# A change to a kernel

A Trainium2 kernel in raw Bass. Each change is traced through the code before it is run; then its result is given, and at the end why.

## The inputs

From the reference program:

~~~python
kernel_name = 'mk_sandwich_d1_jaxref_r8_e04fa8'
_drawn_inputs = setup_inputs
def setup_inputs(seed: int=0):
    np.random.seed(seed)
    _w = jnp.asarray
    def _L0_attn_setup():
        import jax, jax.numpy as jnp
        import numpy as np
        DIM = 256
        HIDDEN = 256
        HEADS = 4
        HD = HIDDEN // HEADS
        EPS = 1e-06
        BATCH = 4
        SEQ = 256
        key = jax.random.key(seed)
        k0, k1, k2, k3 = jax.random.split(key, 4)
        s = 0.02
        x = jax.random.normal(k0, (BATCH, SEQ, DIM), dtype=jnp.float32)
        W_in = jax.random.normal(k1, (HIDDEN, DIM), dtype=jnp.float32) * s
        W_gate = jax.random.normal(k2, (4 * HIDDEN, HIDDEN), dtype=jnp.float32) * s
        b_gate = jnp.zeros((4 * HIDDEN,), dtype=jnp.float32)
        rms_w = jnp.ones((HD,), dtype=jnp.float32)
        W_out = jax.random.normal(k3, (DIM, HIDDEN), dtype=jnp.float32) * s
        return {'x': x, 'W_in': W_in, 'W_gate': W_gate, 'b_gate': b_gate, 'rms_w': rms_w, 'W_out': W_out}
    _L0_attn_in = _L0_attn_setup()
    def _L0_ffn_setup():
        import jax, jax.numpy as jnp
        import numpy as np
        ALPHA = 1.702
        LIMIT = 7.0
        TOP_K = 4
        B, S, H = (1, 128, 256)
        E, D = (16, 256)
        key = jax.random.key(seed)
        ks = jax.random.split(key, 7)
        s = 0.02
        return {'hidden_states': jax.random.normal(ks[0], (B, S, H), dtype=jnp.float32), 'router_weight': jax.random.normal(ks[1], (E, H), dtype=jnp.float32) * s, 'router_bias': jax.random.normal(ks[2], (E,), dtype=jnp.float32) * s, 'gate_up_proj': jax.random.normal(ks[3], (E, H, 2 * D), dtype=jnp.float32) * s, 'gate_up_proj_bias': jax.random.normal(ks[4], (E, 2 * D), dtype=jnp.float32) * s, 'down_proj': jax.random.normal(ks[5], (E, D, H), dtype=jnp.float32) * s, 'down_proj_bias': jax.random.normal(ks[6], (E, H), dtype=jnp.float32) * s}
    _L0_ffn_in = _L0_ffn_setup()
    _d = {'L0_attn_x': _L0_attn_in['x'], 'L0_attn_W_in': _L0_attn_in['W_in'], 'L0_attn_W_gate': _L0_attn_in['W_gate'], 'L0_attn_b_gate': _L0_attn_in['b_gate'], 'L0_attn_rms_w': _L0_attn_in['rms_w'], 'L0_attn_W_out': _L0_attn_in['W_out'], 'L0_ffn_router_weight': _L0_ffn_in['router_weight'], 'L0_ffn_router_bias': _L0_ffn_in['router_bias'], 'L0_ffn_gate_up_proj': _L0_ffn_in['gate_up_proj'], 'L0_ffn_gate_up_proj_bias': _L0_ffn_in['gate_up_proj_bias'], 'L0_ffn_down_proj': _L0_ffn_in['down_proj'], 'L0_ffn_down_proj_bias': _L0_ffn_in['down_proj_bias']}
    _x0 = _d['L0_attn_x']
    _d['L0_attn_x'] = jax.random.normal(jax.random.fold_in(jax.random.key(seed), 1), (16, 256, 256), dtype=_x0.dtype)
    del _x0
    return _d
def setup_inputs(seed=0):
    import zlib
    import numpy as np
    out = dict(_drawn_inputs(seed))
    spreads = {'L0_attn_b_gate': (0.0, 0.1), 'L0_attn_rms_w': (1.0, 0.2)}
    factors = {}
    for name, (base, spread) in spreads.items():
        noise = np.random.default_rng([zlib.crc32(name.encode()), seed]).standard_normal(out[name].shape)
        drawn = base * np.exp(spread * noise) if base else spread * noise
        out[name] = jnp.asarray(drawn.astype(out[name].dtype))
    for name, factor in factors.items():
        out[name] = (out[name] * factor).astype(out[name].dtype)
    return out
~~~

## The kernel

This version passes the check below. Parts that the changes do not touch are left out, as marked.

~~~python
# ... lines 1 to 6 stand in the diff
TOKENS = BATCH * SEQ
HEADS, HD = 4, 64
PAIRS = 2
KT = DIM // P
BLK = 512
BT = BLK // P
NBLK = TOKENS // BLK
NTILE = TOKENS // P
GATES = 4 * DIM
CHUNKS = GATES // P
E, TOPK, FF = 16, 4, 256
ROW = DIM + 2 * E
REGION = TOKENS + P
# ... lines 20 to 30 stand in the diff
PART = 1024
PARTS_GU, PARTS_DN = E * KT * 2 * FF // PART, E * KT * DIM // PART
PARTS = PARTS_GU + PARTS_DN
LATE = 6
AHEAD = 3
EARLY_SPLIT = 8
X_BITS, A_BITS = 11, 9
PER_TURN = 96
C_IDENT, C_HALF, C_IOTA, C_BASE, C_DEST, C_SEL = 0, 128, 130, 146, 162, 178
# ... lines 40 to 47 stand in the diff
    c = np.zeros((P, C_LEN), np.float32)
    p = np.arange(P)
    c[:, C_IDENT:C_IDENT + P] = np.eye(P)
    c[:, C_HALF:C_HALF + 2] = (p[:, None] // HD) == np.arange(2)
    c[:, C_IOTA:C_IOTA + E] = np.arange(E)
    c[:, C_BASE:C_BASE + E] = np.arange(E) * REGION
    c[:, C_DEST:C_DEST + BT * TOPK] = (TOPK * (P * np.arange(BT)[None, :, None] + p[:, None, None])
                                       + np.arange(TOPK)).reshape(P, -1)
    for j in range(BT):
        for q in range(PAIRS):
            for half in range(2):
                lo = C_SEL + (j * PAIRS + q) * P + half * HD
# ... lines 60 to 67 stand in the diff
    for e in range(E):
        for part in range(3):
            b[32 * part + e, B_PICK + e * P:B_PICK + (e + 1) * P] = 1.0
    return c, b
class Link:
    def __init__(self, eng, sem):
        self.eng, self.sem, self.n, self.turn = eng, sem, 0, 0
    def __call__(self, ins, apart=False):
        ins.then_inc(self.sem, 1)
        self.n += 1
        self.eng.wait_ge(self.sem, self.n + self.turn)
        if apart:
            self.eng.nop(nofuse=True)
    def send(self, ins):
        ins.then_inc(self.sem, 1)
        self.n += 1
        return self.n + self.turn
    def wait(self, count):
        self.eng.wait_ge(self.sem, count)
    def start(self, i, per):
        self.turn, self.per, self.first = i * per, per, self.n
    def stop(self, turns):
        assert self.n - self.first == self.per, (self.n - self.first, self.per)
        self.n, self.turn = self.first + self.per * turns, 0
def build(nc, x, w_in, w_gate, b_gate, rms_w, w_out, w_router, b_router, w_gu, b_gu, w_dn, b_dn,
          cst, cstb, out):
    f32, bf16, f16 = mybir.dt.float32, mybir.dt.bfloat16, mybir.dt.float16
    i32, u32 = mybir.dt.int32, mybir.dt.uint32
# ... lines 96 to 98 left out
    ds = bass.ds
    ctx = ExitStack()
    with ctx:
        def sb(name, shape, dt=f32):
            return ctx.enter_context(nc.sbuf_tensor(name, shape, dt))
# ... lines 104 to 110 stand in the diff
        KB = sb("KB", [P, B_LEN], bf16)
        Wd = sb("Wd", [P, NTILE, E])
        bias_gu = sb("bias_gu", [P, 2 * FF], bf16)
        Bdn = sb("Bdn", [E, DIM])
        tab_row = sb("tab_row", [1, TILES], i32)
        tab_e = sb("tab_e", [1, TILES], i32)
        tab_pad = sb("tab_pad", [1, E], i32)
        small = sb("small", [P, 1024])
        arena = sb("arena", [P, 11552])
        PS = ctx.enter_context(nc.psum_tensor("PS", [P, 8, 512], f32))
        W16 = W[:, :].bitcast(f16)
        KBf = W[:, 0:B_LEN]
        ident = K[:, C_IDENT:C_IDENT + P]
        triB, oneB = KB[:, B_TRI:B_TRI + P], KB[:, B_ONE:B_ONE + P]
        at = [0]
        def cut(n, parts=P):
            lo = at[0]
            at[0] += n
            assert at[0] <= 11552
            return arena[0:parts, lo:lo + n]
        WcT = cut(KT * GATES).rearrange("p (k g) -> p k g", k=KT)
        WoT = cut(PAIRS * DIM).rearrange("p (k g) -> p k g", k=PAIRS)
        WrT = cut(KT * E).rearrange("p (k g) -> p k g", k=KT)
        xn = cut(BT * DIM).rearrange("p (j d) -> p j d", j=BT)
        xT = cut(KT * BLK).rearrange("p (k t) -> p k t", k=KT)
        stage = at[0]
        g_o = [cut(PAIRS * BLK).rearrange("p (k t) -> p k t", k=PAIRS) for _ in range(2)]
        cell = [cut(PAIRS * BLK).rearrange("p (k t) -> p k t", k=PAIRS) for _ in range(2)]
        WgT = arena[:, stage:stage + KT * GATES].rearrange("p (k g) -> p k g", k=KT)
        WiT = arena[:, stage + KT * GATES:stage + KT * GATES + KT * DIM].rearrange("p (k g) -> p k g", k=KT)
# ... lines 141 to 143 left out
        bias_src = arena[:, stage - KT * BLK - BT * DIM:stage - KT * BLK - BT * DIM + 2 * FF]
        spread = [arena[:, stage - KT * BLK - BT * DIM + 2 * FF + n * P:
                        stage - KT * BLK - BT * DIM + 2 * FF + (n + 1) * P] for n in range(2)]
        bias_rest = arena[:, stage + 2 * PART:stage + 3 * PART]
# ... lines 148 to 166 stand in the diff
        yz = [cut(BT * DIM).rearrange("p (j d) -> p j d", j=BT) for _ in range(2)]
        zin = [W[:, n * PART:(n + 1) * PART].rearrange("p (k d) -> p k d", k=TOPK) for n in range(ZIN)]
        zs = [W[:, n * PART:(n + 1) * PART].rearrange("p (u k d) -> p u k d", u=2, k=2)
              for n in range(ZIN, ZIN + ZIN // 2)]
        sat = [0]
        def tiny(n, dt=f32, parts=P):
            lo = sat[0]
            sat[0] += n
            assert sat[0] <= 1024
            v = small[0:parts, lo:lo + n]
            return v if dt == f32 else v.bitcast(dt)
        bG = tiny(CHUNKS)
        rmsw = tiny(1)
        bR = tiny(E)
        mv1 = tiny(NTILE * 2).rearrange("p (j s) -> p j s", s=2)
        r1 = tiny(NTILE)
        nv, na, nb_, ny = tiny(NTILE), tiny(NTILE), tiny(NTILE), tiny(NTILE)
        st2 = tiny(BT * 6).rearrange("p (j s) -> p j s", s=6)
        mv2 = tiny(BT * 2).rearrange("p (j s) -> p j s", s=2)
        mv3 = tiny(BT * 2).rearrange("p (j s) -> p j s", s=2)
        mr1 = tiny(NTILE)
        rs = tiny(BT + BT * HEADS)
        r2, mr2, mr3 = tiny(BT), tiny(BT), tiny(BT)
        rT = tiny(P, parts=BT * HEADS)
        top = tiny(BT * 8).rearrange("p (j s) -> p j s", s=8)
        topi = tiny(BT * 8, u32).rearrange("p (j s) -> p j s", s=8)
        logit = tiny(BT * E).rearrange("p (j s) -> p j s", s=E)
        topf = tiny(BT * TOPK).rearrange("p (j s) -> p j s", s=TOPK)
        wexp = tiny(BT * TOPK).rearrange("p (j s) -> p j s", s=TOPK)
        wsum = tiny(BT)
        dest = tiny(BT * TOPK).rearrange("p (j s) -> p j s", s=TOPK)
        slotf = tiny(BT * TOPK).rearrange("p (j s) -> p j s", s=TOPK)
        slot = [tiny(BT * TOPK, i32) for _ in range(2)]
        nt_col, dl_col, end_col = [tiny(1, parts=E) for _ in range(3)]
        cnt_i = tiny(1, i32, parts=E)
        ssq = tiny(PARTS)
# ... lines 203 to 209 stand in the diff
        chosen = sb("chosen", [P, BT, E], bf16)
        before = sb("before", [P, E], bf16)
        mstep = sb("mstep", [P, E])
        ended = xT[0:E, 0, 0:TILES]
        rowf = xT[0:1, 1, 0:TILES]
        s_const, s_w, s_moe, s_gate = sem("s_const"), sem("s_w"), sem("s_moe"), sem("s_gate")
        s_last = sem("s_last")
        s_late, squared, peak_ready, peak_mm = sem("s_late"), sem("squared"), sem("peak_ready"), sem("peak_mm")
        scale_ready, high_done, low_done = sem("scale_ready"), sem("high_done"), sem("low_done")
        s_x = [sem(f"s_x{b}") for b in range(2)]
        bias_zero, bias_in, bias_done = sem("bias_zero"), sem("bias_in"), sem("bias_done")
# ... lines 221 to 233 left out
        rows_sent = [sem(f"rows_sent{b}") for b in range(2)]
        rows_free = sem("rows_free")
        v_link = sem("v_link")
# ... lines 237 to 247 stand in the diff
        zz_ready, zz_free = sem("zz_ready"), sem("zz_free")
        sT_mm, sT_ready = sem("sT_mm"), sem("sT_ready")
        rz_ready, yz_ready, yo_ready = sem("rz_ready"), sem("yz_ready"), sem("yo_ready")
# ... lines 251 to 267 left out
        def experts(eng, first, n):
            _, values = nc.values_load_multi_w_load_instructions(
                tab_e[0:1, ds(first, n)], engines=[eng], min_val=0, max_val=E - 1,
                skip_runtime_bounds_check_because="the table holds counts, capped at the last expert")
            return values
        def tiles(step, name=None):
            known = []
            for j in range(TILES + 3):
                if name and j + 2 >= len(known) and len(known) < TILES:
                    known += experts(name, len(known), min(HELD, TILES - len(known)))
                if name:
                    step(j, known[j] if j < TILES else None, known[j - 3] if j >= 3 else None)
                else:
                    step(j)
        def source(c):
            return W[:, ds((c + AHEAD) * PART, PART)]
        def halves(c, down):
            both = W16[:, ds(c * (2 * PART), 2 * PART)].rearrange("p (e h x) -> p h e x", e=2 if down else 1, h=2)
# ... lines 286 to 289 left out
        def _(sp):
            sp.sem_inc(rows_free, 2)
            sp.sem_inc(low_done, AHEAD)
            sp.sem_inc(squared, 1)
            sp.sem_inc(zz_free, ZIN // 2)
            sp.sem_inc(y2_ready, 2)
            sp.sem_inc(yz_ready, 2)
            def load_x(b):
                sp.dma_start(X[:, BT * b:BT * (b + 1), :], x_v[:, BT * b:BT * (b + 1), :]).then_inc(s_x[b % 2], 16)
            sp.dma_start(WiT, w_in).then_inc(s_gate, 16)
            sp.dma_start(WgT, w_gate).then_inc(s_gate, 16)
            load_x(0)
            sp.dma_start(K[:, :], cst).then_inc(s_const, 16)
            load_x(1)
            sp.dma_start(KBf, cstb).then_inc(s_const, 16)
            sp.dma_start(WoT, w_out).then_inc(s_w, 16)
            sp.dma_start(WrT, w_router).then_inc(s_w, 16)
            sp.dma_start(bG, b_gate).then_inc(s_w, 16)
            sp.dma_start(rmsw, rms_w).then_inc(s_w, 16)
            sp.dma_start(bR, b_router).then_inc(s_w, 16)
            for b in range(2, NBLK):
                sp.wait_ge(s_x[b % 2], 16 * (b // 2))
                load_x(b)
            sp.dma_start(Bdn[:, :], b_dn).then_inc(s_moe, 16)
            sp.wait_ge(kb_ready, 1)
            def load_weights(lo, hi, done):
                w, first = (w_gu, 0) if lo < PARTS_GU else (w_dn, PARTS_GU)
                sp.dma_start(W[:, (lo + AHEAD) * PART:(hi + AHEAD) * PART],
                             w[:, (lo - first) * PART:(hi - first) * PART]).then_inc(done, 16)
            for c in range(0, PARTS - LATE, 2):
                load_weights(c, c + 2, s_moe)
            sp.wait_ge(bias_zero, 1)
            for part in range(3):
                sp.dma_start(bias_src[32 * part:32 * part + E, :], b_gu).then_inc(bias_in, 16)
            sp.wait_ge(y_mm, NBLK)
            for c in range(PARTS - LATE, PARTS - 2, 2):
                load_weights(c, c + 2, s_late)
            sp.wait_ge(log_mm, NBLK)
            load_weights(PARTS - 2, PARTS, s_last)
            sp.wait_ge(tab_ready, 1)
            pad = K[:, C_PAD:C_PAD + ROW]
            for e in range(E):
                first = sp.value_load(tab_pad[0:1, e:e + 1], min_val=e * REGION, max_val=e * REGION + TOKENS)
                sp.dma_start(routed[ds(first, P), :], pad).then_inc(pad_sent, 16)
            sp.dma_start(routed[PAD0:PAD0 + P, :], pad).then_inc(pad_sent, 16)
            sp.wait_ge(pad_sent, 16 * (E + 1))
            for b in range(2):
# ... lines 337 to 347 stand in the diff
            z_v = expert_out[0:ZROWS, :].rearrange("(n p k) d -> n p k d", p=P, k=TOPK)
            def load_z(n, u):
                sp.dma_start(zin[u], z_v[ds(n, 1), :, :, :].rearrange("n p k d -> (n p) k d")).then_inc(z_in[u], 16)
            for u in range(ZIN):
                load_z(u, u)
            with sp.Fori(1, NTILE // ZIN) as i:
                for u in range(ZIN):
                    sp.wait_ge(zs_ready, ZIN * i + (u + 1 - ZIN))
                    load_z(ZIN * i + u, u)
            sp.wait_ge(out_sent, 16 * NBLK)
        @block.tensor
        def _(pe):
            mm = nc.tensor.matmul
            pe.wait_ge(s_gate, 16 * 2)
            for n in range(2):
                for m in range(KT):
                    for k in range(KT):
                        last = mm(PS[:, 2 * n + m, :], WiT[:, k, m * P:(m + 1) * P],
                                  WgT[:, k, n * 512:(n + 1) * 512], start=(k == 0), stop=(k == KT - 1))
                    last.then_inc(wc_mm, 1)
            def transposes_x(t):
                pe.wait_ge(xn_ready, t + 1)
                for k in range(KT):
                    for j in range(BT):
                        last = nc.tensor.transpose(PS[:, k, j * P:(j + 1) * P], xn[:, j, k * P:(k + 1) * P], ident)
# ... lines 373 to 389 left out
            def rms_transpose(t):
                pe.wait_ge(rms_ready, t + 1)
                nc.tensor.transpose(PS[0:BT * HEADS, 6, P:2 * P], rs[:, BT:BT + BT * HEADS], ident).then_inc(rT_mm, 1)
# ... lines 393 to 435 left out
            def peaks(which):
                pe.wait_ge(peak_ready, which + 1)
                nc.tensor.transpose(PS[:, 2, which * P:(which + 1) * P], spread[which], ident).then_inc(peak_mm, 1)
# ... lines 439 to 462 left out
            pe.wait_ge(s_const, 32)
# ... lines 464 to 470 left out
            mm(PS[0:E, 1, 0:1], before[:, :], KB[:, B_ONE:B_ONE + 1], start=True, stop=True).then_inc(cnt_mm, 1)
            pe.wait_ge(nt_ready, 1)
            mm(PS[0:E, 2, 0:1], K[0:E, C_TRI16:C_TRI16 + E], nt_col, start=True, stop=True).then_inc(end_mm, 1)
            pe.wait_ge(cmp_ready, 1)
            mm(PS[0:1, 3, 0:TILES], K[0:E, C_TRI16 + E - 1:C_TRI16 + E], ended, start=True, stop=True)
            mm(PS[0:1, 4, 0:TILES], dl_col, ended, start=True, stop=True).then_inc(tab_mm, 1)
            pe.wait_ge(tab_ready, 1)
            peaks(1)
            pe.wait_ge(bias_done, 1)
            pe.wait_ge(low_done, PARTS + AHEAD)
            def tile_transposes(j):
                pe.wait_ge(xg_in[j % UN], 16 * (j // UN + 1))
# ... lines 483 to 486 left out
            def gate_up(j, e):
# ... lines 488 to 497 left out
                last.then_inc(gu_mm, 1)
            def act_transposes(j):
                pe.wait_ge(act_ready, j + 1)
# ... lines 501 to 504 left out
            def down(j, e):
                pe.wait_ge(y2_ready, j + 1)
# ... lines 507 to 510 left out
                for k in range(KT):
                    hi, lo = [w[:, h * PART // 2 + k * DIM:h * PART // 2 + (k + 1) * DIM] for h in range(2)]
                    mm(acc, ah[j % 2][:, k, :], hi, start=(k == 0), stop=False)
                    mm(acc, ah[j % 2][:, k, :], lo, start=False, stop=False)
                    last = mm(acc, al[j % 2][:, k, :], hi, start=False, stop=(k == KT - 1))
                last.then_inc(y2_mm, 1)
            def tile_step(j, new, old):
                if j == 0:
                    tile_transposes(0)
                if j + 1 < TILES:
                    tile_transposes(j + 1)
                if j >= 2 and j - 2 < TILES:
                    act_transposes(j - 2)
                if j >= 3:
                    down(j - 3, old)
                if j < TILES:
                    gate_up(j, new)
            tiles(tile_step, mybir.EngineType.PE)
            def transpose_weights(g, b):
                pe.wait_ge(ws_ready, g + 1)
                for u in range(BT):
                    last = nc.tensor.transpose(PS[0:E, b, u * P:(u + 1) * P], ws[b][:, u, :], ident)
                last.then_inc(sT_mm, 1)
            def combine(g, b, more=True):
                pe.wait_ge(sT_ready, g + 1)
                pe.wait_ge(yz_ready, g + 1)
                for h in range(2):
                    for u in range(2):
                        mm(PS[:, 2 + 2 * b + h, u * DIM:(u + 1) * DIM], sT[b][:, (2 * h + u) * P:(2 * h + u + 1) * P],
                           Bdn[:, :], start=(u == 0), stop=False)
                if more:
# ... lines 542 to 548 stand in the diff
                    combine(2 * i + b, b)
            combine(NBLK - 2, 0)
            combine(NBLK - 1, 1, False)
        @block.scalar
        def _(act):
# ... lines 554 to 563 left out
            def gate_chunk(t, c, s0):
                kind, q = c // 2, c % 2
# ... lines 566 to 572 left out
                nc.scalar.activation((g_c, g_i, g_f, g_o[s0 % 2])[kind][:, q, :], PS[:, 2 + c % 2, :],
                                     ACT.Exp if kind == 1 else ACT.Tanh, bias=bG[:, c:c + 1],
                                     scale=1.0 if kind < 2 else 0.5).then_inc(gate_act, 1)
                if c == 5:
                    act.wait_ge(gate_act, 8 * t + 6)
                    copy(g_f, g_f, bias=0.5, scale=0.5).then_inc(f_ready, 1)
# ... lines 579 to 592 left out
            def square(t, par, later):
# ... lines 594 to 596 left out
                nc.scalar.activation(csq, cell[par], ACT.Square).then_inc(csq_ready, 1)
# ... lines 598 to 600 left out
            def tanh_c(t):
                act.wait_ge(cn_ready, t + 1)
                nc.scalar.activation(cn, cn, ACT.Tanh, scale=rmsw).then_inc(tanh_ready, 1)
# ... lines 604 to 616 left out
            def squares(c):
                act.wait_ge(squared, c + 1)
                nc.scalar.activation(junk, source(c), ACT.Square, accum_out=ssq[:, ds(c, 1)]).then_inc(squared, 1)
            def high(c, down):
                act.wait_ge(low_done, c + 1)
                hi, lo = halves(c, down)
                nc.scalar.activation(hi, source(c).rearrange("p (e x) -> p e x", e=2 if down else 1), ACT.Copy,
                                     scale=w_scale[down]).then_inc(high_done, 1)
            def step(s, s0, i=None):
# ... lines 626 to 630 left out
                for c in range(CHUNKS):
# ... lines 632 to 637 left out
                    if c == CHUNKS - 1 and s0 == NBLK:
                        act.wait_ge(scale_ready, 1)
# ... lines 640 to 683 left out
            act.wait_ge(scale_ready, 2)
# ... lines 685 to 687 left out
            def evac_tile(j):
                act.wait_ge(tr_mm, j + 1)
                copy(xh[j % 2], PS[:, j % 2, 0:DIM].rearrange("p (k t) -> p k t", k=KT),
                     scale=float(2 ** X_BITS)).then_inc(xh_ready, 1)
            def tile_step(j):
                if j == 0:
                    evac_tile(0)
# ... lines 695 to 709 stand in the diff
                    copy(yb[u], PS[:, 6 + (j + 1) % 2, 0:DIM], scale=wgt[u]).then_inc(y2_ready, 1)
            tiles(tile_step)
            def store(g):
                act.wait_ge(yo_ready, g + 1)
                act.dma_start(out_v[:, ds(BT * g, BT), :], X[:, ds(BT * g, BT), :]).then_inc(out_sent, 16)
            def stage_weights(g, b):
                copy(ws[b], Wd[:, ds(BT * g, BT), :]).then_inc(ws_ready, 1)
# ... lines 717 to 721 left out
            for g in range(NBLK + 2):
# ... lines 723 to 727 left out
                if g >= 2:
                    act.wait_ge(rz_ready, g - 1)
                    for u in range(BT):
                        last = nc.scalar.activation(
                            yz[b][:, u, :], PS[:, 2 + 2 * b + u // 2, (u % 2) * DIM:(u % 2 + 1) * DIM],
                            ACT.Identity, bias=mr2[:, u:u + 1], scale=r2[:, u:u + 1])
# ... lines 734 to 738 left out
        def _(pool):
            def wait(s, n):
                pool.wait_ge(s, n)
                if not isinstance(n, int):
                    pool.nop(nofuse=True)
            def scatter(t):
# ... lines 745 to 747 left out
                for jk in range(BT * TOPK):
# ... lines 749 to 751 left out
                    idx = slot[b][:, jk:jk + 1].bitcast(u32)
                    pool.indirect_dma_start(routed, bass.IndirectOffsetOnAxis(ap=idx, axis=0),
                                            rows[b][:, jk // TOPK, :], None).then_inc(rows_sent[lane], 16)
                for lane in range(2):
                    pool.wait_ge(rows_sent[lane], 16 * per * (t + 1))
# ... lines 757 to 784 stand in the diff
                    wait(zz_free, (ZIN // 2) * i + (u // 2 + 1))
                pool.tensor_tensor(zs[u // 2][:, u % 2], zin[u][:, 0:2, :], zin[u][:, 2:4, :], ALU.add).then_inc(zs_ready, 1)
            with pool.Fori(0, NTILE // ZIN) as i:
# ... lines 788 to 790 left out
        def _(dve):
            v = nc.vector
            L = Link(dve, v_link)
            def newton(w, o, last=None):
                a, b, y, s = na[:, 0:w], nb_[:, 0:w], ny[:, 0:w], nv[:, 0:w]
                L(v.tensor_scalar(a.bitcast(i32), s.bitcast(i32), 1, None, ALU.logical_shift_right))
                L(v.tensor_scalar(y.bitcast(i32), a.bitcast(i32), -1.0, MAGIC, ALU.mult, ALU.add))
                for n in range(3):
                    L(v.tensor_tensor(a, y, y, ALU.mult))
                    L(v.scalar_tensor_tensor(b, a, -0.5, s, ALU.mult, ALU.mult))
                    (last if last and n == 2 else L)(
                        v.scalar_tensor_tensor(y if n < 2 else o, b, 1.5, y, ALU.add, ALU.mult))
            v.memset(before[:, :], 0.0).then_inc(before_ready, 1)
            def stats_x(place):
                for j in range(BT):
                    last = v.bn_stats(st2[:, j, :], X[:, ds(place + j, 1), :].rearrange("p n d -> p (n d)"))
# ... lines 807 to 810 left out
                L(v.tensor_copy(mv1[:, ds(place, BT), :], mv2))
            def norms_x(lo, hi):
                L(v.tensor_scalar(nv[:, 0:hi - lo], mv1[:, lo:hi, 1], LN_EPS, None, ALU.add))
                newton(hi - lo, r1[:, lo:hi])
                v.scalar_tensor_tensor(mr1[:, lo:hi], mv1[:, lo:hi, 0], -1.0, r1[:, lo:hi], ALU.mult,
                                       ALU.mult).then_inc(r1_ready, 1)
# ... lines 817 to 820 left out
            v.tensor_scalar(bG[:, 4:8], bG[:, 4:8], 0.5, None, ALU.mult).then_inc(half_b, 1)
            dve.wait_ge(s_const, 32)
# ... lines 823 to 859 left out
            def block_norms(t, mid, old):
# ... lines 861 to 872 left out
                if old:
                    v.scalar_tensor_tensor(mr3, mv3[:, :, 0], -1.0, rs[:, 0:BT], ALU.mult, ALU.mult).then_inc(r3_ready, 1)
# ... lines 875 to 877 left out
            def y_norm(done=r2_ready):
# ... lines 879 to 881 left out
                L.wait(n)
                n = L.send(v.tensor_scalar(y.bitcast(i32), a.bitcast(i32), -1.0, MAGIC, ALU.mult, ALU.add))
                for turn in range(3):
                    yield
                    L.wait(n)
                    n = L.send(v.tensor_tensor(a, y, y, ALU.mult))
                    yield
                    L.wait(n)
                    n = L.send(v.scalar_tensor_tensor(b, a, -0.5, x, ALU.mult, ALU.mult))
                    yield
                    L.wait(n)
                    n = L.send(v.scalar_tensor_tensor(r2 if turn == 2 else y, b, 1.5, y, ALU.add, ALU.mult))
                yield
                L.wait(n)
                v.scalar_tensor_tensor(mr2, mv2[:, :, 0], -1.0, r2, ALU.mult, ALU.mult).then_inc(done, 1)
            def scale_cell(t, par):
                dve.wait_ge(rb_mm, t + 1)
                v.tensor_tensor(cn, cell[par], PS[:, 4:6, :], ALU.mult).then_inc(cn_ready, 1)
            def hidden(t, par):
                dve.wait_ge(tanh_ready, t + 1)
                v.scalar_tensor_tensor(hT, g_o[par], 1.0, cn, ALU.add, ALU.mult).then_inc(h_ready, 1)
            JK = [P, BT, TOPK, E]
            def choose(t, par):
                dve.wait_ge(log_mm, t + 1)
                L(v.tensor_tensor(logit, PS[:, 7, 0:BT * E].rearrange("p (j e) -> p j e", e=E),
                                  bR.unsqueeze(1).to_broadcast([P, BT, E]), ALU.add), True)
# ... lines 908 to 913 left out
                v.tensor_tensor(wexp, top[:, :, 0:TOPK], top[:, :, 0:1].to_broadcast([P, BT, TOPK]),
                                ALU.subtract).then_inc(wdiff, 1)
                L(v.tensor_copy(topf, topi[:, :, 0:TOPK]))
                L(v.tensor_tensor(oh[:, :, :, :], K[:, C_IOTA:C_IOTA + E].unsqueeze(1).unsqueeze(1).to_broadcast(JK),
                                  topf.unsqueeze(3).to_broadcast(JK), ALU.is_equal))
                with nc.allow_low_precision("counts up to four are exact in bfloat16"):
                    v.tensor_reduce(chosen[:, :, :], oh[:, :, :, :].rearrange("p j k e -> p j e k"), AX,
                                    ALU.add).then_inc(chosen_ready, 1)
            def row_tails(t, par):
                def product(src):
                    return L.send(v.tensor_tensor(prod[:, :, :, :], oh[:, :, :, :], src.unsqueeze(3).to_broadcast(JK),
                                                  ALU.mult))
                def total(o):
                    return L.send(v.tensor_reduce(o, prod[:, :, :, :].rearrange("p j k e -> p j e k"), AX, ALU.add))
                Wb = Wd[:, ds(BT * t, BT), :]
                n = product(dest)
                dve.wait_ge(wexp_ready, t + 1)
# ... lines 931 to 937 stand in the diff
                L.send(v.tensor_scalar(dest, dest, float(TOPK * BLK), None, ALU.add))
                n = L.send(v.tensor_tensor(wexp, wexp, wsum.unsqueeze(2).to_broadcast([P, BT, TOPK]), ALU.mult))
                yield
                L.wait(n)
                n = product(wexp)
                yield
                L.wait(n)
# ... lines 945 to 951 stand in the diff
                dve.wait_ge(rank_mm, t + 1)
                L(v.tensor_tensor(slot_e[:, :, :], PS[:, 7, 256:256 + BT * E].rearrange("p (j e) -> p j e", e=E),
                                  K[:, C_BASE:C_BASE + E].unsqueeze(1).to_broadcast([P, BT, E]), ALU.add))
                L(v.tensor_tensor(prod[:, :, :, :], oh[:, :, :, :],
                                  slot_e[:, :, :].unsqueeze(2).to_broadcast(JK), ALU.mult))
                L(v.tensor_reduce(slotf, prod[:, :, :, :], AX, ALU.add))
                v.tensor_copy(slot[par].rearrange("p (j k) -> p j k", k=TOPK), slotf).then_inc(slot_ready, 1)
                L(v.tensor_reduce(mstep[:, :], chosen[:, :, :].rearrange("p j e -> p e j"), AX, ALU.add))
                v.tensor_tensor(before[:, :], before[:, :], mstep[:, :], ALU.add).then_inc(before_ready, 1)
            def alternate(one, other):
                chains = [one, other]
# ... lines 963 to 966 left out
            def scales(which):
# ... lines 968 to 970 left out
                v.tensor_copy(spread[which], peak.to_broadcast([P, P])).then_inc(peak_ready, 1)
                dve.wait_ge(peak_mm, which + 1)
                L(v.tensor_reduce(peak_all, PS[:, 2, which * P:(which + 1) * P], AX, ALU.max))
# ... lines 974 to 979 stand in the diff
                    power(w_scale[0], -1, 205)
# ... lines 981 to 991 stand in the diff
                dve.nop(nofuse=True)
                hi, lo = halves(c, down)
                v.scalar_tensor_tensor(lo, source(c).rearrange("p (e x) -> p e x", e=2 if down else 1), w_scale[down],
                                       hi, ALU.mult, ALU.subtract).then_inc(low_done, 1)
# ... lines 996 to 1002 stand in the diff
                yield L(v.tensor_copy(mid_part, rest))
                yield L(v.tensor_tensor(rest, rest, mid_part, ALU.subtract))
                yield v.tensor_copy(bias_gu[64:96, :], rest[64:96, :]).then_inc(bias_done, 1)
            def step(s, s0, i=None):
# ... lines 1007 to 1018 left out
                if s0 == NBLK:
                    dve.wait_ge(xT_mm, KT * NBLK)
                    v.memset(bias_src, 0.0).then_inc(bias_zero, 1)
# ... lines 1022 to 1047 left out
            L(v.tensor_tensor(tab_pad[:, :], PS[0:1, 0, 0:E], K[0:1, C_BASE:C_BASE + E], ALU.add))
            L(v.tensor_scalar(cnt_i, PS[0:E, 1, 0:1], float(P - 1), None, ALU.add))
            L(v.tensor_scalar(cnt_i, cnt_i, 7, None, ALU.logical_shift_right))
            L(v.tensor_copy(nt_col, cnt_i))
            v.tensor_scalar(dl_col, nt_col, -float(P), float(REGION), ALU.mult, ALU.add).then_inc(nt_ready, 1)
            low(EARLY_SPLIT - 2, 0)
            dve.wait_ge(end_mm, 1)
            L(v.tensor_copy(end_col, PS[0:E, 2, 0:1]))
            v.tensor_scalar(ended, K[0:E, C_TILE:C_TILE + TILES], end_col, None, ALU.is_ge).then_inc(cmp_ready, 1)
            low(EARLY_SPLIT - 1, 0)
            dve.wait_ge(tab_mm, 1)
            L(v.scalar_tensor_tensor(rowf, K[0:1, C_TILE:C_TILE + TILES], float(P), PS[0:1, 4, 0:TILES],
                                     ALU.mult, ALU.add))
            L(v.tensor_scalar(tab_row[:, :], rowf, float(PAD0), None, ALU.min))
            v.tensor_scalar(tab_e[:, :], PS[0:1, 3, 0:TILES], float(E - 1), None, ALU.min).then_inc(tab_ready, 1)
            scales(1)
            parts = bias_parts()
            for c in range(EARLY_SPLIT, PARTS_GU):
                low(c, 0)
                next(parts, None)
            with dve.Fori(0, PARTS_DN // 4) as i:
                for n in range(PARTS_GU, PARTS_GU + 4):
                    low(4 * i + n, 1)
            def x_low(j):
                dve.wait_ge(xh_ready, j + 1)
                v.scalar_tensor_tensor(xl[j % 2], PS[:, j % 2, 0:DIM].rearrange("p (k t) -> p k t", k=KT),
                                       float(2 ** X_BITS), xh[j % 2], ALU.mult, ALU.subtract).then_inc(xl_ready, 1)
            def a_low(j):
                dve.wait_ge(ah_ready, j + 1)
                v.scalar_tensor_tensor(al[j % 2], PS[:, 4 + j % 2, 0:FF].rearrange("p (k t) -> p k t", k=KT),
                                       act_scale, ah[j % 2], ALU.mult, ALU.subtract).then_inc(al_ready, 1)
            def tile_step(j):
                b = j % 2
                if j == 0:
                    x_low(0)
# ... lines 1083 to 1096 stand in the diff
            def sum_pairs(g, b, h):
                dve.wait_ge(zs_ready, BT * g + (2 * h + 2))
                dve.nop(nofuse=True)
                dve.wait_ge(zz_free, 2 * g + (h + 3))
                v.tensor_tensor(zz[h], zs[2 * b + h][:, :, 0, :], zs[2 * b + h][:, :, 1, :],
                                ALU.add).then_inc(zz_ready, 1)
            def add_z(g, b):
                dve.wait_ge(yz_ready, g + 3)
                for u in range(BT):
                    Xu = X[:, ds(BT * g + u, 1), :]
                    last = v.tensor_tensor(Xu, Xu, yz[b][:, u:u + 1, :], ALU.add)
                    if u < BT - 1:
                        yield
                last.then_inc(yo_ready, 1)
            def group(g, b, first=False, last=False):
                def rest():
                    if not last:
                        for h in range(2):
                            sum_pairs(g + 1, 1 - b, h)
                            yield
                    if not first:
                        yield from add_z(g - 1, 1 - b)
                dve.wait_ge(zz_free, 2 * g + 6)
                stats(lambda j: PS[:, 2 + 2 * b + j // 2, (j % 2) * DIM:(j % 2 + 1) * DIM], mv2, LN_EPS)
# ... lines 1121 to 1131 left out
def kernel(**inputs):
# ... lines 1133 to 1143 left out
    arrays = {
# ... lines 1145 to 1148 left out
        "rms_w": np.ascontiguousarray(np.tile(a["L0_attn_rms_w"], 2).reshape(P, 1)),
# ... lines 1150 to 1166 left out
~~~

## The check

Each version is built for the chip and then run in the instruction-level simulator with its race detector on. The run must end, and the outputs must be finite and agree with the reference within bounds. A version can fail by a data race, a semaphore race, a deadlock, NaN or inf, wrong values, a read of memory that it has not written, or a refusal by the build. The simulator fills memory that was never written with NaN and refuses most reads of bytes that still belong to an earlier tile. The race detector takes semaphore waits and drains, with what follows from them, as order. Queue order serves between TensorE's matmuls and transposes, except in the row-tile case below; on another engine it does not order a compute instruction's write after an earlier compute instruction's read, whatever the distance. It also counts as data races, when nothing orders them, two engines on one PSUM bank and 32-partition quadrant, reads included; two matmuls from different row tiles of one tiling mode into one bank and quadrant; and two Pool instructions in which different Q7 cores both read or both write the same 16 partitions, the cores being counted from each operand's start partition. A wait on an engine's compute instruction covers its earlier compute instructions. Most reads of SBUF or PSUM bytes last written under another tensor's name are refused, padding included.

## Change 1, to the kernel above

~~~diff
--- before.py
+++ after.py
@@ -1,6 +1,7 @@
 import concourse.bass as bass
 from concourse import mybir
 from contextlib import ExitStack
+import math
 import numpy as np
 P = 128
 BATCH, SEQ, DIM = 16, 256, 256
@@ -20,11 +21,13 @@
 PAD0 = E * REGION
 ZROWS = TOKENS * TOPK
 TILES = -(-(ZROWS + E * (P - 1)) // P)
-UN = 6
+UN = 8
 TURNS = -(-TILES // UN)
 TILES = TURNS * UN
 HELD = 16
 LIMIT, ALPHA = 7.0, 1.702
+GLU_TOP = LIMIT * (1.0 + math.tanh(LIMIT * ALPHA / 2))
+EXP_LOW = 40
 LN_EPS, RMS_EPS = 1e-5, 1e-6
 MAGIC = float(0x5F3759DF)
 ZIN = 8
@@ -40,8 +43,7 @@
 C_TILE = C_SEL + 8 * P
 C_TRI16 = C_TILE + TILES
 C_PAD = C_TRI16 + E
-C_DUMP = C_PAD + ROW
-C_LEN = C_DUMP + UN
+C_LEN = C_PAD + ROW
 B_TRI, B_ONE, B_PICK = 0, 128, 256
 B_LEN = B_PICK + E * P
 def constants():
@@ -60,8 +62,7 @@
                 c[j * HEADS + 2 * q + half, lo:lo + HD] = 1.0
     c[:, C_TILE:C_TILE + TILES] = np.arange(TILES)
     c[:E, C_TRI16:C_TRI16 + E] = np.arange(E)[:, None] <= np.arange(E)
-    c[:, C_PAD + DIM:C_PAD + DIM + E] = 2 * ZROWS
-    c[:, C_DUMP:C_DUMP + UN] = ZROWS + P * np.arange(UN) + p[:, None]
+    c.view(np.int32)[:, C_PAD + DIM:C_PAD + ROW:2] = ZROWS + P * np.arange(E) + p[:, None]
     b = np.zeros((P, B_LEN), np.float32)
     b[:, B_TRI:B_TRI + P] = p[:, None] < p
     b[:, B_ONE:B_ONE + P] = 1.0
@@ -104,7 +105,7 @@
         def sem(name):
             return ctx.enter_context(nc.semaphore(name))
         routed = nc.dram_tensor("routed", [PAD0 + P, ROW], f32, kind="Internal").ap()
-        expert_out = nc.dram_tensor("expert_out", [ZROWS + UN * P, DIM], f32, kind="Internal").ap()
+        expert_out = nc.dram_tensor("expert_out", [ZROWS + E * P, DIM], f32, kind="Internal").ap()
         X = sb("X", [P, NTILE, DIM])
         W = sb("W", [P, (PARTS + AHEAD) * PART])
         K = sb("K", [P, C_LEN])
@@ -148,19 +149,18 @@
         junk = cut(PART // 2).bitcast(bf16)
         rows = [cut(BT * ROW).rearrange("p (j d) -> p j d", j=BT) for _ in range(2)]
         at[0] = 0
-        xg = [cut(ROW) for _ in range(UN)]
+        xg = [cut(DIM) for _ in range(UN)]
+        identY = cut(P)
         xh, xl, ah, al = [[cut(DIM // 2).bitcast(f16).rearrange("p (k t) -> p k t", k=KT) for _ in range(2)]
                           for _ in range(4)]
-        gate = [cut(FF) for _ in range(2)]
         up = [cut(FF) for _ in range(2)]
         sg = [cut(FF) for _ in range(2)]
         glu = [cut(FF) for _ in range(2)]
         act_ = [cut(FF) for _ in range(2)]
         yb = [cut(DIM) for _ in range(UN)]
-        dst = [cut(1).bitcast(u32) for _ in range(UN)]
-        dstf = [cut(1) for _ in range(UN)]
-        wgt = [cut(1) for _ in range(UN)]
-        wraw = [cut(1) for _ in range(UN)]
+        meta = [cut(2) for _ in range(UN)]
+        dst = [m[:, 0:1].bitcast(u32) for m in meta]
+        wgt = [m[:, 1:2] for m in meta]
         zz = [cut(2 * DIM).rearrange("p (u d) -> p u d", u=2) for _ in range(2)]
         sT = [cut(BT * P, E) for _ in range(2)]
         ws = [cut(BT * E).rearrange("p (j e) -> p j e", j=BT) for _ in range(2)]
@@ -203,7 +203,7 @@
         peak, peak_all, expo = tiny(1), tiny(1), tiny(1, i32)
         w_scale = [tiny(1), tiny(1)]
         gu_one, gu_inv, act_scale, y_inv = tiny(1), tiny(1), tiny(1), tiny(1)
-        gu_hi, gu_lo = tiny(1), tiny(1)
+        gu_hi, gu_lo, glu_hi, tanh_scale = tiny(1), tiny(1), tiny(1), tiny(1)
         oh = sb("oh", [P, BT, TOPK, E])
         prod = sb("prod", [P, BT, TOPK, E])
         slot_e = sb("slot_e", [P, BT, E])
@@ -237,11 +237,12 @@
         cnt_mm, nt_ready, end_mm, cmp_ready = sem("cnt_mm"), sem("nt_ready"), sem("end_mm"), sem("cmp_ready")
         tab_mm, tab_ready, pad_sent = sem("tab_mm"), sem("tab_ready"), sem("pad_sent")
         xg_in = [sem(f"xg_in{u}") for u in range(UN)]
+        meta_in = [sem(f"meta_in{u}") for u in range(UN)]
+        identY_ready = sem("identY_ready")
         tr_mm, xh_ready, xl_ready, gu_mm = sem("tr_mm"), sem("xh_ready"), sem("xl_ready"), sem("gu_mm")
-        gate_ready, sg_ready, act_ready = sem("gate_ready"), sem("sg_ready"), sem("act_ready")
+        sg_ready, act_ready = sem("sg_ready"), sem("act_ready")
         aT_mm, ah_ready, al_ready, y2_mm = sem("aT_mm"), sem("ah_ready"), sem("al_ready"), sem("y2_mm")
         y2_ready = sem("y2_ready")
-        dst_copied, dst_ready = sem("dst_copied"), sem("dst_ready")
         y_sent = [sem(f"y_sent{u}") for u in range(UN)]
         z_in = [sem(f"z_in{u}") for u in range(ZIN)]
         zs_ready = sem("zs_ready")
@@ -337,11 +338,14 @@
                 sp.wait_ge(rows_sent[b], 16 * BT * TOPK * NBLK // 2)
             def load_tile(j, u):
                 r = sp.value_load(tab_row[0:1, j:j + 1], min_val=0, max_val=PAD0)
-                sp.dma_start(xg[u], routed[ds(r, P), :]).then_inc(xg_in[u], 16)
-            for j in range(TILES):
+                e = sp.value_load(tab_e[0:1, j:j + 1], min_val=0, max_val=E - 1)
                 if j >= UN:
                     sp.wait_ge(tr_mm, j + 1 - UN)
-                    sp.wait_ge(dst_ready, j + 1 - UN)
+                sp.dma_start(xg[u], routed[ds(r, P), 0:DIM]).then_inc(xg_in[u], 16)
+                if j >= UN:
+                    sp.wait_ge(y_sent[u], 16 * (j // UN))
+                sp.dma_start(meta[u], routed[ds(r, P), ds(e * 2 + DIM, 2)]).then_inc(meta_in[u], 16)
+            for j in range(TILES):
                 load_tile(j, j % UN)
             for u in range(UN):
                 sp.wait_ge(y_sent[u], 16 * TURNS)
@@ -542,7 +546,8 @@
                     transpose_weights(g + 1, 1 - b)
                 for h in range(2):
                     pe.wait_ge(zz_ready, 2 * g + (h + 1))
-                    mm(PS[:, 2 + 2 * b + h, :], ident, zz[h], start=False, stop=True).then_inc(zz_free, 1)
+                    mm(PS[:, 2 + 2 * b + h, :], identY, zz[h], start=False, stop=True).then_inc(zz_free, 1)
+            pe.wait_ge(identY_ready, 1)
             transpose_weights(0, 0)
             with pe.Fori(0, NBLK // 2 - 1) as i:
                 for b in range(2):
@@ -695,15 +700,16 @@
                 if j + 1 < TILES:
                     evac_tile(j + 1)
                 if 0 <= j - 1 < TILES:
-                    act.wait_ge(gate_ready, j)
-                    nc.scalar.activation(sg[(j + 1) % 2], gate[(j + 1) % 2], ACT.Tanh, scale=ALPHA / 2).then_inc(sg_ready, 1)
+                    act.wait_ge(gu_mm, j)
+                    nc.scalar.activation(sg[(j + 1) % 2], PS[:, 2 + (j + 1) % 2, 0:FF], ACT.Tanh,
+                                         scale=tanh_scale).then_inc(sg_ready, 1)
                 if 0 <= j - 2 < TILES:
                     act.wait_ge(aT_mm, j - 1)
                     copy(ah[j % 2], PS[:, 4 + j % 2, 0:FF].rearrange("p (k t) -> p k t", k=KT),
                          scale=act_scale).then_inc(ah_ready, 1)
                 if j >= 3:
                     u = (j - 3) % UN
-                    act.wait_ge(dst_ready, j - 2)
+                    act.wait_ge(meta_in[u], 16 * ((j - 3) // UN + 1))
                     if j - 3 >= UN:
                         act.wait_ge(y_sent[u], 16 * ((j - 3) // UN))
                     act.wait_ge(y2_mm, j - 2)
@@ -757,28 +763,12 @@
                 pool.sem_inc(rows_free, 1)
             for t in range(NBLK):
                 scatter(t)
-            pool.wait_ge(tab_ready, 1)
-            def tile_step(j, e, _):
-                if j >= 2 and j - 2 < TILES:
-                    u = (j - 2) % UN
-                    wait(y2_ready, j + 1)
-                    pool.indirect_dma_start(expert_out, bass.IndirectOffsetOnAxis(ap=dst[u], axis=0),
-                                            yb[u], None).then_inc(y_sent[u], 16)
-                if j < TILES:
-                    u = j % UN
-                    turn = j // UN
-                    if turn:
-                        wait(y_sent[u], 16 * turn)
-                    wait(xg_in[u], 16 + 16 * turn)
-                    pool.tensor_copy(wraw[u], xg[u][:, ds(e + (DIM + E), 1)])
-                    pool.tensor_copy(dstf[u], xg[u][:, ds(e + DIM, 1)]).then_inc(dst_copied, 1)
-                    wait(dst_copied, j + 1)
-                    pool.tensor_scalar(wgt[u], wraw[u], y_inv, None, ALU.mult)
-                    pool.tensor_scalar(dst[u], dstf[u], K[:, C_DUMP + u:C_DUMP + u + 1], None,
-                                       ALU.min).then_inc(dst_ready, 1)
-            pool.wait_ge(scale_ready, 2)
-            pool.wait_ge(bias_done, 1)
-            tiles(tile_step, mybir.EngineType.Pool)
+            for j in range(TILES):
+                u = j % UN
+                pool.wait_ge(meta_in[u], 16 * (j // UN + 1))
+                pool.wait_ge(y2_ready, j + 3)
+                pool.indirect_dma_start(expert_out, bass.IndirectOffsetOnAxis(ap=dst[u], axis=0),
+                                        yb[u], None).then_inc(y_sent[u], 16)
             def pair_sums(n, u, i):
                 wait(z_in[u], 16 * i + 16)
                 if u % 2 == 0:
@@ -931,7 +921,9 @@
                 m = L.send(v.tensor_reduce(wsum, wexp, AX, ALU.add))
                 yield
                 L.wait(m)
-                total(rows[par][:, :, DIM:DIM + E])
+                tails = rows[par][:, :, DIM:ROW].rearrange("p j (e two) -> p j e two", two=2)
+                with nc.allow_low_precision("one row number below 2^24 is the only term"):
+                    total(tails[:, :, :, 0].bitcast(i32))
                 m = L.send(v.reciprocal(wsum, wsum))
                 yield
                 L.wait(m)
@@ -945,7 +937,7 @@
                 n = total(Wb)
                 yield
                 L.wait(n)
-                n = L.send(v.tensor_scalar(rows[par][:, :, DIM + E:ROW], Wb, 0.5, None, ALU.mult))
+                n = L.send(v.tensor_scalar(tails[:, :, :, 1], Wb, 0.5, None, ALU.mult))
                 yield
                 L.wait(n)
             def slots(t, par):
@@ -974,6 +966,7 @@
                 L(v.tensor_scalar(expo, peak_all.bitcast(i32), 23, None, ALU.logical_shift_right))
                 L(v.tensor_scalar(expo, expo, 1, None, ALU.add))
                 L(v.tensor_scalar(expo, expo, 1, None, ALU.logical_shift_right))
+                L(v.tensor_scalar(expo, expo, EXP_LOW, None, ALU.max))
                 def power(o, sign, exponent):
                     return v.tensor_scalar(o.bitcast(i32), expo, sign * 2.0 ** 23, exponent * 2.0 ** 23, ALU.mult, ALU.add)
                 if which == 0:
@@ -981,11 +974,15 @@
                     power(gu_inv, 1, 49 - X_BITS)
                     power(act_scale, 1, 49 - X_BITS + A_BITS)
                     L(power(gu_one, -1, 205 + X_BITS))
-                    v.tensor_scalar(gu_lo, gu_one, -LIMIT, None, ALU.mult)
-                    L(v.tensor_scalar(gu_hi, gu_one, LIMIT, None, ALU.mult))
+                    v.tensor_scalar(gu_lo, gu_one, 1.0 - LIMIT, None, ALU.mult)
+                    v.tensor_scalar(glu_hi, gu_one, GLU_TOP, None, ALU.mult)
+                    v.tensor_scalar(tanh_scale, gu_inv, ALPHA / 2, None, ALU.mult)
+                    v.tensor_tensor(act_scale, act_scale, gu_inv, ALU.mult)
+                    L(v.tensor_scalar(gu_hi, gu_one, 1.0 + LIMIT, None, ALU.mult))
                 else:
                     power(w_scale[1], -1, 205)
                     L(power(y_inv, 1, 49 - A_BITS))
+                    v.tensor_scalar(identY, ident, y_inv, None, ALU.mult).then_inc(identY_ready, 1)
                 dve.sem_inc(scale_ready, 1)
             def low(c, down):
                 dve.wait_ge(high_done, c + 1)
@@ -996,7 +993,8 @@
             def bias_parts():
                 rest, mid_part = bias_rest[:, 0:2 * FF], bias_rest[:, 2 * FF:3 * FF].bitcast(bf16)
                 dve.wait_ge(bias_in, 48)
-                yield L(v.tensor_scalar(bias_src[:, :], bias_src[:, :], gu_one, None, ALU.mult))
+                yield L(v.tensor_scalar(bias_src[:, 0:FF], bias_src[:, 0:FF], gu_one, None, ALU.mult))
+                yield L(v.tensor_scalar(bias_src[:, FF:2 * FF], bias_src[:, FF:2 * FF], 1.0, gu_one, ALU.add, ALU.mult))
                 yield L(v.tensor_copy(bias_gu[:, :], bias_src[:, :]))
                 yield L(v.tensor_tensor(rest, bias_src[:, :], bias_gu[:, :], ALU.subtract))
                 v.tensor_copy(bias_gu[32:64, :], rest[32:64, :])
@@ -1083,14 +1081,13 @@
                     x_low(1)
                 if j < TILES:
                     dve.wait_ge(gu_mm, j + 1)
-                    v.tensor_scalar(gate[b], PS[:, 2 + b, 0:FF], gu_inv, LIMIT, ALU.mult, ALU.min).then_inc(gate_ready, 1)
                     L.send(v.tensor_scalar(up[b], PS[:, 2 + b, FF:2 * FF], gu_hi, gu_lo, ALU.min, ALU.max))
                 if j + 2 < TILES:
                     x_low(j + 2)
                 if j < TILES:
                     dve.wait_ge(sg_ready, j + 1)
-                    L(v.scalar_tensor_tensor(glu[b], sg[b], 1.0, gate[b], ALU.add, ALU.mult))
-                    v.scalar_tensor_tensor(act_[b], up[b], gu_one, glu[b], ALU.add, ALU.mult).then_inc(act_ready, 1)
+                    L(v.scalar_tensor_tensor(glu[b], sg[b], 1.0, PS[:, 2 + b, 0:FF], ALU.add, ALU.mult))
+                    v.scalar_tensor_tensor(act_[b], glu[b], glu_hi, up[b], ALU.min, ALU.mult).then_inc(act_ready, 1)
                 if 0 <= j - 1 < TILES:
                     a_low(j - 1)
             tiles(tile_step)
~~~

### Trace

1. The diff, hunk by hunk.
   - `UN` goes from 6 to 8. `GLU_TOP` and `EXP_LOW` are added, and `C_DUMP` is dropped.
   - The pad row now holds int32 row numbers in every second tail column. `expert_out` gets E*P spare rows.
   - Arena: `xg` is 256 columns each, and `identY` and `meta` are new. `gate`, `dstf` and `wraw` go. `dst` and `wgt` become views of `meta`.
   - `glu_hi`, `tanh_scale`, `meta_in[u]` and `identY_ready` are new. `gate_ready`, `dst_copied` and `dst_ready` go.
   - SP loads `xg` and an 8-byte `meta` per row.
   - PE combines with `identY`.
   - ACT takes tanh straight from PSUM bank 2 or 3.
   - Pool only scatters.
   - DVE writes interleaved tails, new scales, a bias plus one, and reads the gate half from PSUM after the tanh.

2. Tile count. ZROWS = 4096*4 = 16384, plus 16*127 = 2032, gives 18416, and the ceiling over 128 is 144. With UN = 8, TURNS = 18 and TILES = 144, as before (24*6). The table shapes stand.

3. Pad row. Columns C_PAD+256 to C_PAD+288 with step 2 are 16 columns, and the right side has shape (128, 16). Values run from 16384 to 16384+2047. `expert_out` has 16384+2048 rows, so the indices stay in bounds.

4. Arena layout, in columns.
   - `xg` 0-2048, `identY` 2048-2176, eight fp16 tiles of 128 to 3200.
   - `up`, `sg`, `glu`, `act_` at 512 each, to 5248. `yb` 8*256, to 7296. `meta` 8*2, to 7312.
   - `zz` to 8336, `sT` to 9360, `ws` to 9488, `yz` to 11536. The limit is 11552, so the assertion holds.

5. Does `identY` land on live bytes? It covers the start of `WoT` (2048-2560). DVE writes it in `scales(1)`, after waiting on `tab_mm`, a late PE instruction issued after all the `WoT` matmuls. A wait on it covers the earlier ones, so this closes. PE reads it after `identY_ready`.

6. Does `meta` land on live bytes? `stage` = 2048+512+32+1024+1024 = 4640. `bias_rest` is `arena[:, stage + 2 * PART:stage + 3 * PART]`, that is 6688-7712. In `bias_parts`, `rest` is 6688-7200 and `mid_part` is `bias_rest[:, 2 * FF:3 * FF]`, that is 7200-7456. All of `meta`, 7296-7312, lies inside `mid_part`.

7. Who orders the two? DVE runs `bias_parts` after `tab_ready` and `scales(1)`, one piece after each `low(c, 0)` from c = 8, and it ends with `bias_done`. SP, after `tab_ready`, sends the pads and waits on `pad_sent` and `rows_sent`. For j = 0..7 it then issues `sp.dma_start(meta[u], ...)` with no further wait, since both slot waits need `j >= UN`. The printed SP lines have no wait on `bias_done` or anything DVE signals after `tab_ready`. In the old version Pool wrote `dst` and `wgt` only after `pool.wait_ge(bias_done, 1)`, and that wait left with the Pool block. So the DMA write of `meta[0]` and the writes and reads of `mid_part` are unordered. If the DMA lands first, bf16 bias pieces replace destination row numbers as well. This is a data race on SBUF.

8. The PSUM reads of the gate. Tile 0: PE fills bank 2 and raises `gu_mm` to 1. DVE step 0 waits `gu_mm` >= 1 and reads `PS[:, 2, FF:2*FF]` into `up[0]`. ACT step 1 waits `gu_mm` >= 1 and reads `PS[:, 2 + (1+1) % 2, 0:FF]`, bank 2 too, on all partitions. Is anything between them? ACT formerly waited on `gate_ready` and read `gate` in SBUF; both are gone.

9. Could another chain order them? `up` signals only `v_link`, which ACT does not wait on in the printed lines. Before tanh of tile 0, ACT runs `evac_tile(2)` on `tr_mm` >= 3. The transposes of tile 2 need bank 0 free, which could depend on `x_low(0)`, and DVE issues that before `up` of tile 0. The next DVE signal, `xl_ready` from `x_low(2)`, feeds `gate_up(2)`, which is later than tanh of tile 0. `act_ready` of tile 0 itself needs `sg_ready`. The reverse order is missing too, since DVE waits `sg_ready` only after `up`. Tile 70 in bank 2 and tile 143 in bank 3 repeat the pattern; at the last tiles no `evac_tile` remains either. The Trainium skill's PSUM page says ScalarE and VectorE reading one bank and quadrant at once collide even on disjoint columns, and the check counts it.

10. The later gate read, `scalar_tensor_tensor(glu[b], sg[b], 1.0, PS[:, 2 + b, 0:FF], ...)`, follows `sg_ready`. It has one PSUM input and one SBUF input, which is legal. This read closes.

11. Deadlock? For j = 8, SP waits `tr_mm` >= 1, then `y_sent[0]` >= 16. Tile 0's `down` is in PE step 3 and needs transposes up to tile 4 only, already loaded. Pool waits `y2_ready` >= 3, with SP's initial 2 plus tile 0's increment. No cycle forms.

12. Arithmetic. (1+tanh)·gate is clipped at LIMIT·(1+tanh(LIMIT·ALPHA/2)). That function rises for positive gate, so the late clip equals the early one. `up` carries the plus one through its bias, with limits 1-7 and 1+7. The extra `gu_one` factor is undone by `act_scale` times `gu_inv`. Both are settled by the link wait on `gu_one` before being used. The values agree.

13. Tails. DVE writes row number and weight at stride 2, and `meta` reads column DIM + 2e for 2. The i32 output sits inside `allow_low_precision`, so the build has no shown ground to object.

14. Weighing. The run should build and reach the expert phase. Two unordered pairs stand on every schedule: the `meta` DMA against `mid_part`, and ACT against DVE on banks 2 and 3. The first comes earlier and the second recurs for each tile. Both are data races, and the detector should report one of them before any value is compared.

Verdict before the run: it fails with a data race (chance of passing: 3 in 100).

### Result

The version failed with a data race.

~~~text
RaceCondition: Single-core race (core 0)
WRITE(arena) without proper synchronization with prior op READ(arena) which is DVE instruction #817, but this WRITE is only synchronized with DVE instructions through #794. The current op is SDMA packets on HWDGE queue of SP (qSPDynamicHW) engines 0,1,2,3,4,5,6,7,8,9,10,11,12,13,14,15 (#51 on engine 0).
Prior Instruction I-23481 : DVE TensorTensor out=[dt.float32@arena_set+6688:[[11552, 128], [1, 512]]] in=[dt.float32@arena_set+6688:[[11552, 128], [1, 512]], dt.bfloat16@arena_set+14400:[[23104, 128], [1, 512]]] op=AluOpType.subtract  update:S[v_link]++1
Current Instruction I-361 :  SP DMACopy out=[dt.float32@arena_set+7296:[[11552, 128], [1, 2]], R64[SP_bcreg0_lo:SP_bcreg0_hi]] in=[dt.float32@routed_set:R[SP_tmp_359][[288, 128], [1, 2]], R64[SP_bcreg0_lo:SP_bcreg0_hi]] queue=qSPDynamicHW mode=Copy oob_is_err=True cce_op=AluOpType.bypass single_packet=False ant_dge_precooked=True  update:S[meta_in0]+=16
~~~

## Trying a fix

Step 7 found it: DVE's subtract into 6688-7200 reads `mid_part`, bf16 column 14400 being word 7200; the `meta[0]` write at 7296 falls inside it, with DVE ordered only through #794. SP needs `bias_done`. Steps 8 and 9's PSUM pair likewise needs a signal from `up` to ACT.

~~~diff
--- before.py
+++ after.py
@@ -241,5 +241,5 @@
         identY_ready = sem("identY_ready")
         tr_mm, xh_ready, xl_ready, gu_mm = sem("tr_mm"), sem("xh_ready"), sem("xl_ready"), sem("gu_mm")
-        sg_ready, act_ready = sem("sg_ready"), sem("act_ready")
+        up_ready, sg_ready, act_ready = sem("up_ready"), sem("sg_ready"), sem("act_ready")
         aT_mm, ah_ready, al_ready, y2_mm = sem("aT_mm"), sem("ah_ready"), sem("al_ready"), sem("y2_mm")
         y2_ready = sem("y2_ready")
@@ -346,4 +346,5 @@
                     sp.wait_ge(y_sent[u], 16 * (j // UN))
                 sp.dma_start(meta[u], routed[ds(r, P), ds(e * 2 + DIM, 2)]).then_inc(meta_in[u], 16)
+            sp.wait_ge(bias_done, 1)
             for j in range(TILES):
                 load_tile(j, j % UN)
@@ -701,5 +702,5 @@
                     evac_tile(j + 1)
                 if 0 <= j - 1 < TILES:
-                    act.wait_ge(gu_mm, j)
+                    act.wait_ge(up_ready, j)
                     nc.scalar.activation(sg[(j + 1) % 2], PS[:, 2 + (j + 1) % 2, 0:FF], ACT.Tanh,
                                          scale=tanh_scale).then_inc(sg_ready, 1)
@@ -1082,5 +1083,5 @@
                 if j < TILES:
                     dve.wait_ge(gu_mm, j + 1)
-                    L.send(v.tensor_scalar(up[b], PS[:, 2 + b, FF:2 * FF], gu_hi, gu_lo, ALU.min, ALU.max))
+                    v.tensor_scalar(up[b], PS[:, 2 + b, FF:2 * FF], gu_hi, gu_lo, ALU.min, ALU.max).then_inc(up_ready, 1)
                 if j + 2 < TILES:
                     x_low(j + 2)
~~~

`bias_done` covers the last `mid_part` read and needs no expert tile, so no cycle forms. `up_ready` places tanh after DVE's read; `sg_ready` carries that order back to DVE, replacing the `v_link` count. ACT still gets `gu_mm` through DVE. The remaining risk is `expert_out`: trailing tiles at `PAD0` with expert 15 scatter to the same spare rows, with no wait between different slots. Left-out lines could also hide something, but success is more likely. Chance of passing: 72 in 100.

The patched version failed with a data race.

~~~text
RaceCondition: Single-core race (core 0)
WRITE(expert_out) without proper synchronization with prior op WRITE(expert_out) that updates y_sent0 to 288, but this WRITE only waited on y_sent0 >= 272. Both are SDMA packets (numbered per (queue, engine) ring, over the whole run, in the order their producers registered them): prior is packet #264 on SWDGE queue 0 (qPoolDynamic) engine 1; current is packet #265 on SWDGE queue 0 (qPoolDynamic) engine 0: different SDMA engines of one queue, and nothing but a waited semaphore orders packets across engines. Remedy: wait the earlier DMA's semaphore before issuing the later one, or keep every pac [cut]
[cut]
~~~

### A second try, on top of the first

The first two faults appear gone; the one feared for `expert_out` now shows, with the message's end cut. `y_sent0` at 288 = 16*18 marks tile 136; a later scatter knows only 272, tile 128. The change replaced per-slot `C_DUMP` rows by rows per expert. Trailing tiles all take `PAD0` and expert 15, so they name rows ZROWS + 15*128 + p, as do the pad rows in expert 15's last tile. `y_sent[u]` separates only tiles eight apart. The repair must order scatters that can share those rows. Real tiles number at least ZROWS // P = 128. If exactly 128, tile 127 has no pad rows, so the earliest possible sharing pair is 128 and 129. From 129 on, Pool should wait for the preceding scatter. This keeps the new layout, whereas distinct rows would need another dump table.

~~~diff
--- before.py
+++ after.py
@@ -769,4 +769,6 @@
                 pool.wait_ge(meta_in[u], 16 * (j // UN + 1))
                 pool.wait_ge(y2_ready, j + 3)
+                if j > ZROWS // P:
+                    pool.wait_ge(y_sent[(j - 1) % UN], 16 * ((j - 1) // UN + 1))
                 pool.indirect_dma_start(expert_out, bass.IndirectOffsetOnAxis(ap=dst[u], axis=0),
                                         yb[u], None).then_inc(y_sent[u], 16)
~~~

For tile 137 Pool waits `y_sent[0]` >= 288, exactly the missing count; each later tile waits for its predecessor, so the chain covers all shared rows. The awaited scatter is already issued and needs nothing from Pool, so no deadlock forms. The slot's next increment comes from a scatter issued after the wait, so the count is safe. Within one scatter, rows differ by p. Values or the left-out combine lines remain the risk. Chance of passing: 84 in 100.

The patched version passed the check.

The run confirms that waiting from tile 129 on removes the scatter race. The patched version was not run on a chip. The wait on `bias_done` cures the reported `arena` race. Of writes to the same rows, the waits from tile 129 on order only spare-row writes: `z_v` takes `expert_out[0:ZROWS, :]`, so no printed line reads those rows, and for the outputs these waits only quiet the check. The patch also orders more than needed: real tiles from 129 on with distinct rows also wait for the scatter before them, and the first `xg` loads wait for `bias_done` although only `meta` needed it. The `up_ready` hunk was not tested alone, so its need is unproven.

## Why change 1 failed

Two accesses to the same bytes, at least one of them a write, need an order: the check counts a pair without one as a race, and the Trainium skill's architecture page calls unsynced concurrent access a real hazard. Before the change, `pool.wait_ge(bias_done, 1)` protected the bytes and `C_DUMP` gave each slot its own spare rows. A chip has no order here either, so bias pieces or row indices could be corrupted (not run).

The trace in hindsight. Steps 6 and 7 decided the first failure: the overlap in columns and the lost wait. Steps 8 and 9 reported ACT and DVE reading banks 2 and 3 together; no run reported that fault, and step 9 leaned partly on left-out PE lines. Step 3 checked the pad indices for bounds but not for sharing between tiles, and step 14 counted two unordered pairs. The second run showed one more, the scatters to shared spare rows, which the patched version orders.

To carry over. When a block is removed and its buffer gets a new writer on another queue, recompute the buffer's columns against every alias in the arena, and check that the new writer is ordered, by a wait or by what follows from one, after each use of those bytes that the removed block's waits covered. When spare rows are indexed anew, check also which transfers in flight can share one.
